# A change to a kernel

A Trainium2 kernel in raw Bass. Each change is traced through the code before it is run; then its result is given, and at the end why.

## The inputs

The reference program's inputs, by name, type and shape:

~~~text
x: float32 [12500, 96]
src: int32 [200000]
dst: int32 [200000]
edge_attr_17: float32 [200000, 17]
L0_gnn_W1: float32 [96, 17]
L0_gnn_b1: float32 [96]
L0_gnn_W2: float32 [96, 96]
L0_gnn_b2: float32 [96]
L0_gnn_Ws: float32 [96, 96]
L0_gnn_bs: float32 [96]
L0_gnn_Wn: float32 [96, 96]
L0_gnn_bn: float32 [96]
L1_gnn_Wp1: float32 [96, 96]
L1_gnn_bp1: float32 [96]
L1_gnn_Ws1: float32 [96, 96]
L1_gnn_Wn1: float32 [96, 96]
L1_gnn_b1: float32 [96]
L1_gnn_Wp2: float32 [96, 96]
L1_gnn_bp2: float32 [96]
L1_gnn_Ws2: float32 [96, 96]
L1_gnn_Wn2: float32 [96, 96]
L1_gnn_b2: float32 [96]
~~~

## The kernel

This version passes the check below. Parts that the changes do not touch are left out, as marked.

~~~python
from contextlib import ExitStack
import numpy as np
import concourse.bass as bass
from concourse import mybir
ALU = mybir.AluOpType
ACT = mybir.ActivationFunctionType
AX = mybir.AxisListType
F32 = mybir.dt.float32
BF16 = mybir.dt.bfloat16
I32 = mybir.dt.int32
F8 = mybir.dt.float8e4
P = 128
N, E, D, ED = 12500, 200000, 96, 17
# ... lines 14 to 19 left out
GQ = 4
# ... lines 21 to 28 left out
SIZES = [C] * ((NBLK - sum(SHORT)) // C) + SHORT
NC = len(SIZES)
assert sum(SIZES) == NBLK and NC % 2 == 0
# ... lines 32 to 47 left out
def start(j):
    return sum(SIZES[:j]) if isinstance(j, int) else j * C
def gathered_blocks(i, s, j):
    return sum(SIZES[s:j:2]) if isinstance(j, int) else i * C
def build_by_partition(nc, memory, signals, src, dst, ea, x_rows, x_pm, xT, w1z, b1, w2a, wsa, wn, wpsa, out):
    def sb(name, shape, dt=F32):
        return memory.enter_context(nc.sbuf_tensor(name, shape, dt))
# ... lines 55 to 145 left out
    h_ready, h_copied, w_ready, msg_done = sem("h_ready"), sem("h_copied"), sem("w_ready"), sem("msg_done")
# ... lines 147 to 173 left out
    def sync_program(sp):
        sp.sem_inc(step_done, 2 * G + 1)
        sp.sem_inc(h_copied, 2)
# ... lines 177 to 204 left out
        for ph in range(3):
# ... lines 206 to 272 left out
        for ph in range(3):
# ... lines 274 to 306 left out
    def tensor_program(pe):
# ... lines 308 to 314 left out
        def hidden(i, s, b, g):
            bank = (s * NG + g) % 2
            pe.wait_ge(h_copied, b * NG + (g + 1))
            nc.tensor.matmul(ps_h[bank][0:D, :], w1z_sb[:, g, :], ea_sb[:, s, :], start=True, stop=True
                             ).then_inc(h_ready, 1)
        def weight(i, s, b, g):
            bank = (s * NG + g) % 2
            pe.wait_ge(h_copied, b * NG + (g + 3))
# ... lines 323 to 352 left out
        for ph in range(3):
# ... lines 354 to 358 left out
            def agg_transposes(i, s, j):
                n = size(j)
                pe.wait_ge(agg_gathered[s], gathered_blocks(i, s, j) * 16 + (ph * sum(SIZES[s::2]) + n) * 16)
# ... lines 362 to 403 left out
    def scalar_program(act):
        act.wait_ge(weights_loaded, 16 * 6)
        act.wait_ge(tables_ready, 2)
        def edge(i, s, b):
            for g in range(-(-steps_of(b) // GQ)):
# ... lines 409 to 411 left out
                nc.scalar.activation(hT[0:D, bank, :], ps_h[bank][0:D, :], ACT.Relu, bias=b1_sb[:, 0:1]
                                     ).then_inc(h_copied, 1)
# ... lines 414 to 418 left out
        for ph in range(3):
            def root(count, j, eps):
# ... lines 421 to 423 left out
                nc.scalar.activation(stat[:, 1, 0:n], of, ACT.Sqrt, bias=eps[:, 0:1]).then_inc(std_ready, 1)
# ... lines 425 to 438 left out
            def copy_products(i, s, j):
# ... lines 440 to 444 left out
                for q in banks:
                    last = nc.scalar.activation(m_sb[:, s, 2 * q:min(2 * q + 2, n), :], ms[q][:, :, 0:D],
                                                ACT.Relu, bias=zero_col[:, 0:1])
# ... lines 448 to 473 left out
    def vector_program(dve):
# ... lines 475 to 497 left out
        v.tensor_scalar(ends_b[:, 0, :], ones[:, 0:D], ends_f[:, 0:1], None, ALU.mult)
        v.tensor_scalar(ends_b[:, 1, :], ones[:, 0:D], ends_f[:, 1:2], None, ALU.mult).then_inc(ends_ready, 1)
# ... lines 500 to 507 left out
        chain(v.tensor_reduce(head_n[:, :], same_first[:, :], AX.X, ALU.add))
        v.tensor_tensor(head_idx[:, :], head_n[:, :], head_base[:, :], ALU.add)
# ... lines 510 to 513 left out
        chain(v.tensor_tensor(pass_row[:, :], whole_row[:, :], cont_row[:, :], ALU.mult))
        for ph in range(3):
            merge = ALU.add if ph == 0 else ALU.max
            def edge(i, s, b):
                steps = steps_of(b)
                dve.wait_ge(step_done, b * G + (ph * T + G + 1))
                v.tensor_scalar(keep_b[:, s, 0:steps], keep[:, bass.ds(b * G, steps)], 0.0, None, ALU.add).then_inc(keep_copied, 1)
# ... lines 521 to 529 left out
                for g in range(steps):
# ... lines 531 to 535 left out
                    if ph == 0 and g % GQ == 0:
                        n, g_end = g // GQ, min(g + GQ, steps)
                        dve.wait_ge(w_ready, b * NG + (n + 3))
                        v.tensor_tensor(flat(ring[:, s, g:g_end]), ps_w[(s * NG + n) % 2][:, 0:(g_end - g) * D],
                                        flat(ring[:, s, g:g_end]), ALU.mult).then_inc(msg_done, 1)
# ... lines 541 to 543 left out
                    v.scalar_tensor_tensor(run[:, s, g, :], before, keep_b[:, s, g:g + 1], ring[:, s, g, :],
                                           ALU.mult, merge).then_inc(step_done, 1)
# ... lines 546 to 550 left out
            v.tensor_tensor_scan(carry[:, 1:P + 1], pass_row[:, :], ps_t[0][0:D, 0:P], 0.0, ALU.mult, merge
                                 ).then_inc(carried, 1)
            dve.wait_ge(carried, ph + 1)
            v.tensor_tensor(carry_in[:, :], cont_row[:, :], carry[:, 0:P], ALU.mult).then_inc(carry_ready, 1)
            if ph == 0:
                dve.wait_ge(hist_summed, 1)
                chain(v.tensor_tensor_scan(nodes_cum[:, :], ones[:, 0:NBLK], ps_ms[1][:, P:P + NBLK], 0.0, ALU.mult, ALU.add))
                chain(v.tensor_tensor(end_a[:, :], nodes_cum[:, :], ps_ms[1][:, P:P + NBLK], ALU.subtract))
                chain(v.tensor_tensor(end_b[:, :], ps_ms[1][:, 0:NBLK], end_a[:, :], ALU.add))
                v.tensor_scalar(end_a[:, :], end_b[:, :], -float(ZROW + 1), None, ALU.add)
                chain(v.tensor_scalar(some[:, :], hist[:, :], 0.0, None, ALU.is_gt))
                chain(v.tensor_tensor(end_b[:, :], end_a[:, :], some[:, :], ALU.mult))
                chain(v.tensor_scalar(end_idx[:, 0:NBLK], end_b[:, :], float(ZROW), None, ALU.add))
# ... lines 564 to 572 left out
            def node(i, s, j):
# ... lines 574 to 580 left out
                def layer_norm(out_ap, count):
# ... lines 582 to 590 left out
                    for c in range(n):
                        last = v.tensor_scalar(out_ap[:, c, :], t1[:, c, :], mean_var[:, c, 0:1], stat[:, 2, c:c + 1],
                                               ALU.subtract, ALU.mult)
                    last.then_inc(node_ready, 1)
                def l2_scale(count):
                    link(v.tensor_tensor(sq[:, 0:n, :], t2[:, 0:n, :], t2[:, 0:n, :], ALU.mult))
                    v.tensor_reduce(stat[:, 0, 0:n], sq[:, 0:n, :], AX.X, ALU.add).then_inc(var_in, 1)
# ... lines 598 to 603 left out
                for c0 in range(0, n, 4):
                    c1 = min(n, c0 + 4)
                    last = v.tensor_tensor(flat(before[:, c0:c1]), ps_o[c0 // 4][:, 0:(c1 - c0) * D],
                                           flat(self_in[:, s, c0:c1]), ALU.add)
                link(last)
                v.memset(scratch[:, 0:1], 0.0).then_inc(o_used, 1)
                if ph == 0:
                    link(v.scalar_tensor_tensor(t1[:, 0:n, :], t1[:, 0:n, :], 0.0, res_in[:, s, 0:n], ALU.max, ALU.add))
                    dve.wait_ge(new_stored[s], i * 16 + 16)
                    layer_norm(node_new[:, s], j + 1)
                elif ph == 1:
                    link(v.tensor_scalar(t2[:, 0:n, :], t1[:, 0:n, :], 0.0, None, ALU.max))
                    l2_scale(j + (NC + 1))
                    v.tensor_tensor(node_new[:, s, 0:n], t2[:, 0:n, :], wide(2), ALU.mult).then_inc(node_ready, 1)
                else:
                    l2_scale(j * 2 + (2 * NC + 1))
                    for c in range(n):
                        last = v.scalar_tensor_tensor(t1[:, c, :], t2[:, c, :], stat[:, 2, c:c + 1], res_in[:, s, c, :],
                                                      ALU.mult, ALU.add)
# ... lines 623 to 633 left out
BEP = (BNB - 1) * BE + P * BGL
B_STEPS = (BNB - 1) * (BG - 1) + BGL - 1
K = 8
BT = BNB // K
assert BT * K == BNB
SLOTS = 4
B_NG = -(-BG // GQ)
B_TILE = 32
assert B_NG * B_TILE <= P and ED <= B_TILE
B_SIZES = [C] * BT
BNC = len(B_SIZES)
assert sum(B_SIZES) == NBLK
K_LOAD, K_SUMS, K_FIRST, K_SECOND, K_THIRD, K_STORE = 2, 3, 4, 5, 6, 7
AGG_ROWS = NP + P
U = 4
ND = K - U
NX = BT * ND
HALO = 48
XT = 3
XS = XT * P
CELLS = NBLK // 2
CQ = 4
CHUNKS = -(-CELLS // CQ)
ABUF = 3
LBUF = 3
UNITS = U + 1
M3_PARTS = [0, 2 * C, 6 * C, 10 * C, 12 * C, NBLK]
CELL_PARTS = [3, 3, 2, 2]
LAST_PARTS = [2, 2, 2, 3]
assert U * sum(CELL_PARTS) + sum(LAST_PARTS) == CELLS
assert NBLK % 2 == 0
def cells_of(u, part):
    at = u * sum(CELL_PARTS) + sum((CELL_PARTS if u < U else LAST_PARTS)[:part])
# ... lines 667 to 672 stand in the diff
    return range(u * CHUNKS // UNITS, (u + 1) * CHUNKS // UNITS)
def unit_chunks_done(u, part):
    return [p for p in range(CHUNKS) if chunk_cells(p)[-1] in cells_of(u, part)]
def cell_bank(cell):
    return 2 if cell == CELLS - 1 else cell % 4
def b_steps(b):
    return BGL if isinstance(b, int) and b == BNB - 1 else BG
def b_groups(b):
    return -(-b_steps(b) // GQ)
def b_tiles(b, g):
    return range(g * GQ, min((g + 1) * GQ, b_steps(b)))
def b_gathers(J, k, b, g):
    n = min((g + 1) * GQ, BG) - g * GQ
    missing = n - len(b_tiles(b, g))
    return J * (16 * n * (K // SLOTS)) + 16 * (n * (k // SLOTS + 1) - missing)
def b_size(j):
    return B_SIZES[j] if isinstance(j, int) else C
def b_blocks(j, per):
    return bass.ds((sum(B_SIZES[:j]) if isinstance(j, int) else j * C) * per, b_size(j) * per)
def build_by_batch(nc, ctx, bounds_f, bounds_i, bounds_ready, fits, regular, regular_ready, src, dst, nxt, prv, far, near,
                   ea, x_rows, x_pm, xT, w1r, b1, w2a, wsa, wn, wpsa, out):
    def sb(name, shape, dt=F32, memory=ctx):
        return memory.enter_context(nc.sbuf_tensor("b_" + name, shape, dt))
# ... lines 696 to 706 left out
    low_tab = nc.dram_tensor("b_low_tab", (NX, CELLS * P), BF16).ap()
    xidx_tab = nc.dram_tensor("b_xidx_tab", (P, NX * XT), I32).ap()
    xrelq_tab = nc.dram_tensor("b_xrelq_tab", (P, NX * XT), BF16).ap()
    xrel_tab = nc.dram_tensor("b_xrel_tab", (NX, XS + 2), BF16).ap()
    src_idx = sb("src_idx", [P, SLOTS, BG], I32)
    ring = sb("ring", [P, SLOTS, BG, D])
    end_rel = sb("end_rel", [P, BNB, BG], BF16)
    keep = sb("keep", [P, BNB, BG])
    head_rel = sb("head_rel", [P, BNB])
    passes = sb("passes", [P, BNB])
    starts = sb("starts", [P, BNB])
    carry_at = sb("carry_at", [P, BNB])
    goes_on = sb("goes_on", [P, BNB])
    keep_b = sb("keep_b", [P, 2, BG])
    iota1 = sb("iota1", [P, P])
    row_i = sb("row_i", [P, 1], I32)
# ... lines 723 to 728 stand in the diff
    hot_carry_x = sb("hot_carry_x", [P, ND, P])
    hot_head = sb("hot_head", [P, 2, P])
    pass_bc = sb("pass_bc", [P, 2, D])
    pass_row = sb("pass_row", [D, P])
    held = sb("held", [D, 2, P + 1])
    held_in = sb("held_in", [P, D])
    head_add = sb("head_add", [P, D])
    rows_out = sb("rows_out", [P, 2, D])
    rows_x = sb("rows_x", [P, ND, D])
    ident = sb("ident", [P, P])
    ones = sb("ones", [P, P])
    far_any = sb("far_any", [P, 2])
    most = sb("most", [P, 1])
    bad = sb("bad", [1, 2])
    regular_f = sb("regular_f", [1, 1])
    agg = sb("agg", [P, C, D])
# ... lines 745 to 765 left out
    with ExitStack() as early:
        iota_i = sb("iota_i", [P, P], I32, early)
        rel = sb("rel", [P, BNB, BG], F32, early)
        w1r_sb = sb("w1r_sb", [B_NG * B_TILE, D], F32, early)
        b1_sb = sb("b1_sb", [D, 1], F32, early)
        w2a_sb = sb("w2a_sb", [D1, D], F32, early)
        before = sb("before", [P, P], F32, early)
        ea_sb = sb("ea_sb", [B_NG * B_TILE, 2, GQ * P], F32, early)
        hT = sb("hT", [D1, B_NG, GQ * P], F32, early)
# ... lines 775 to 813 left out
    a_sb = sb("a_sb", [P, ABUF, 2, ND, CQ * P], BF16)
# ... lines 815 to 817 left out
    low_in = sb("low_in", [P, LBUF, ND, CQ * P], BF16)
# ... lines 819 to 836 left out
    gathered0 = [[sem(f"b_gathered0_{s}_{g}") for g in range(B_NG)] for s in range(SLOTS)]
    gathered1 = [[sem(f"b_gathered1_{s}_{g}") for g in range(B_NG)] for s in range(U)]
# ... lines 839 to 841 left out
    h_ready, h_copied, w_ready, msg_done = sem("b_h_ready"), sem("b_h_copied"), sem("b_w_ready"), sem("b_msg_done")
# ... lines 843 to 856 left out
    low_stored, low_loaded = sem("b_low_stored"), [sem(f"b_low_loaded{i}") for i in range(LBUF)]
    distance_ready, near_made, far_made = sem("b_distance_ready"), sem("b_near_made"), sem("b_far_made")
# ... lines 859 to 879 left out
    def is_int(v, at):
        return isinstance(v, int) and v == at
    def o_banks(ph, j):
        return ps_o_end if ph == 0 and is_int(j, BNC - 1) else ps_o[ph]
    def ms_banks(ph, j):
        return ps_ms_end if ph == 0 and is_int(j, BNC - 1) else ps_ms[ph]
    def begun_before(J, u):
        return is_int(J, 0) and u == 0
    def straight(body, tail, n):
        for J in range(BT):
# ... lines 890 to 892 left out
    def turns(eng, body, tail, n=K):
        for k in range(n):
            body(0, k)
        with eng.Fori(1, BT - 1) as J:
            for k in range(n):
                body(J, k)
        for k in range(n):
            body(BT - 1, k)
        tail()
    def sync_program(sp):
# ... lines 903 to 909 left out
        for to, of in [(dst_i, dst), (nxt_i, nxt), (prv_i, prv), (far_i, far)]:
# ... lines 911 to 918 left out
        for ph in range(3):
# ... lines 920 to 925 left out
        for ph in range(3):
            base, node_base, turn = ph * BNB, ph * BNC, (ph - 1) * BT
# ... lines 928 to 970 left out
            def body_sums(J, k):
                b, s, d = J * K + k, k % SLOTS, J * ND + k // 2
                last = is_int(J, BT - 1)
                for g in range(B_NG):
# ... lines 975 to 978 left out
                if not (last and k >= K - 2):
                    sp.wait_ge(h_ready, b * B_NG + B_NG)
                    sp.dma_start(ea_sb[:, k % 2, :], ea[:, bass.ds(b + 2, 1), :].rearrange("a b c -> a (b c)")
                                 ).then_inc(ea_loaded[k % 2], 16)
                if not is_int(b, 0):
                    store_rows(b - 1, rows_out[:, (k - 1) % 2, :])
                if not is_int(J, 0):
# ... lines 986 to 994 left out
                if k % 2 == 0:
                    if not (last and k == K - 2):
                        if not is_int(d, 0):
                            sp.wait_ge(hots_ready, d)
                        load_near(d + 1, (k // 2 + 1) % 2)
                elif not (last and k == K - 1):
                    if not is_int(d, 0):
                        store_places(d - 1, (k // 2 - 1) % 2)
                    store_low(d)
                if last and k == 3:
                    sp.wait_ge(low_stored, 16 * ND)
                    for g in range(LBUF):
                        load_low(g)
                if last and k in (1, 3, 5):
                    if k == 1:
                        sp.wait_ge(m3_stored, 16 * (BNC - 2) + 16)
                    for i in ((0, 1), (2,), (3,))[k // 2]:
                        load_parts(0, i)
# ... lines 1013 to 1019 stand in the diff
            def load_parts(of, i):
                j0, j1 = M3_PARTS[i:i + 2]
                sp.dma_start(m3_sb[:, j0:j1, :, :], m3_tab[of][:, j0:j1, :, :]).then_inc(m3_loaded[i], 16)
            def next_parts(i):
                sp.wait_ge(cell_ready, (BT - 1) * CELLS + (turn * CELLS + M3_PARTS[i + 1] // 2))
                load_parts(ph, i)
            def load_places(J):
                sp.dma_start(x_idx[:, :], xidx_tab[:, bass.ds(J * (ND * XT), ND * XT)]).then_inc(xidx_loaded, 16)
            def load_runs(J):
                sp.dma_start(x_rows_in[:, :, :],
                             xrel_tab[bass.ds(J * ND, ND), 0:XS + 1].unsqueeze(0).to_broadcast([D, ND, XS + 1])).then_inc(xrow_loaded, 16)
                sp.dma_start(x_rel[:, 0, :], xrelq_tab[:, bass.ds(J * (ND * XT), ND * XT)]).then_inc(xrel_loaded, 16)
                for i in range(ND):
                    sp.dma_start(x_rel[:, 1, i * XT:(i + 1) * XT],
                                 xrel_tab[bass.ds(J * ND + i, 1), 2:2 + XS].rearrange("a (c q) -> q (a c)", c=XT), allow_slow_non_contiguous=True
                                 ).then_inc(xrel_loaded, 16)
            def body_max(J, u):
                last, later = is_int(J, BT - 1), not is_int(J, 0)
# ... lines 1038 to 1047 left out
                for p in unit_chunks(u):
                    g = (J + turn) * CHUNKS + p + ABUF + LBUF
                    if g < 2 * BT * CHUNKS:
                        load_low(g)
                if u < U and more:
                    for g in range(B_NG):
# ... lines 1054 to 1061 left out
                if u == 2 and ph == 1 and not (is_int(J, 0) or is_int(J, 1)):
# ... lines 1063 to 1072 left out
            def tail():
# ... lines 1074 to 1091 left out
                if ph == 0:
                    for g in range(LBUF, LBUF + 2):
# ... lines 1094 to 1103 left out
            if ph == 1:
# ... lines 1105 to 1107 left out
                for g in range(LBUF + 2, ABUF + LBUF):
# ... lines 1109 to 1115 left out
    def gpsimd_program(pool):
# ... lines 1117 to 1134 left out
        for ph in range(1, 3):
            turn = (ph - 1) * BT
            pool.wait_ge(m_stored, 16 * BNC * ph + 16)
            def body_max(J, u):
                later = not is_int(J, 0)
# ... lines 1140 to 1157 left out
    def tensor_program(pe):
# ... lines 1159 to 1165 left out
        for ph in range(3):
            base, node_base, turn = ph * BNB, ph * BNC, (ph - 1) * BT
# ... lines 1168 to 1205 left out
            def weight(b, g):
                pe.wait_ge(h_copied, b * B_NG + (g + 1))
                if not (is_int(b, 0) and g < 2):
                    pe.wait_ge(msg_done, b * B_NG + (g - 1))
# ... lines 1210 to 1213 left out
            def add_up(b, q, s, g):
# ... lines 1215 to 1217 left out
                pe.wait_ge(msg_done, b * B_NG + (g + 1))
                for t in b_tiles(b, g):
                    mm = nc.tensor.matmul(ps_sum[:, 0:D], hot[:, q, t, :], ring[:, s, t, :], start=t == 0,
                                          stop=is_int(b, 0) and t == b_steps(b) - 1)
                if g == b_groups(b) - 1:
                    if not is_int(b, 0):
# ... lines 1224 to 1236 left out
                    mm = nc.tensor.matmul(ps_low[:, 0:3 * XT], hot_q[:, t, :], vals_c[:, t, :, :].rearrange("p v c -> p (v c)"),
                                          start=t == 0, stop=t == BG - 1)
                mm.then_inc(comp_ready, 1)
            def body_sums(J, k):
                b, q, s, d = J * K + k, k % 2, k % SLOTS, J * ND + k // 2
                later, last = not is_int(J, 0), is_int(b, BNB - 1)
                n = b_groups(b)
                for g in range(n):
                    if g + 2 < n:
                        weight(b, g + 2)
                    elif not last:
                        weight(b + 1, g + 2 - n)
                    add_up(b, q, s, g)
                    if g == 0 and later and k in (K_FIRST, K_THIRD):
                        pe.wait_ge(comp_copied, d)
                    if g == 0 and later and k == K_FIRST:
# ... lines 1253 to 1259 stand in the diff
                            products_copied(J - 1)
                        if k % 2:
                            pe.wait_ge(prefix_read, d + 1)
                            pe.wait_ge(low_copied, d + 1)
                        elif not is_int(d, 0):
                            pe.wait_ge(comp_copied, d)
                        hidden(J, k + 1, b + 1)
                if not last:
                    pe.wait_ge(h_copied, b * B_NG + (B_NG + b_groups(b + 1)))
                else:
                    pe.wait_ge(prefix_read, d + 1)
                    pe.wait_ge(low_copied, d + 1)
                if later and k == K_SUMS:
                    sums_turned(J - 1)
                if later and k == K_SECOND:
                    nodes_turned(J - 1)
                if k % 2:
                    pack_places(d)
                else:
                    low_parts(d)
            def dense(J, u, part, of=ph):
                turn = (of - 1) * BT
                unit = J * CELLS + turn * CELLS
                for cell in cells_of(u, part):
                    if cell == CELLS - 1:
                        pe.wait_ge(cell_done, unit + (cell - 1))
                    elif cell >= 4:
                        pe.wait_ge(cell_done, unit + (cell - 3))
                    elif cell == 2 and not (is_int(J, 0) and of == 1):
                        pe.wait_ge(cell_done, unit)
# ... lines 1290 to 1296 stand in the diff
                            pe.wait_ge(m3_loaded[M3_PARTS.index(j)], 16 * of)
                        for part3 in range(3):
                            mm = nc.tensor.matmul(ps_cell[cell_bank(cell)][0:D, :].rearrange("p (s n) -> p s n", s=ND),
                                                  m3_sb[:, j, part3, :], a_sb[:, g % ABUF, h, :, at:at + P],
                                                  start=h == 0 and part3 == 0, stop=h == 1 and part3 == 2)
                    mm.then_inc(cell_ready, 1)
            def row(n, q):
                pe.wait_ge(pass_ready, n + 1)
                nc.tensor.matmul(ps_chain[0:D, ROW], pass_bc[:, q, :], ident[:, :], start=True, stop=True).then_inc(row_ready, 1)
            def extract(n, b, u):
                pe.wait_ge(step_done, n * (BG - 1) + (BG - 1))
                pe.wait_ge(row_copied, n + 1)
                pe.transpose(ps_chain[0:D, LAST], ring[:, u, BG - 1, :], ident[:, :]).then_inc(last_T, 1)
                pe.wait_ge(hot_ready, n + 1)
                pe.wait_ge(rows_ready, b + (base + 1))
                for t in range(BG):
                    mm = nc.tensor.matmul(ps_agg[:, 0:D], hot[:, 0, t, :], ring[:, u, t, :], start=t == 0, stop=t == BG - 1)
# ... lines 1314 to 1359 left out
            def body_max(J, u):
                later, n = not is_int(J, 0), J * U + turn * U + u
# ... lines 1362 to 1400 left out
            def tail():
                if ph:
                    x_turn(BT - 1)
                    x_turn_back(BT - 1)
                    x_extract(BT - 1)
                    x_carry(BT - 1, False)
# ... lines 1407 to 1441 left out
    def scalar_program(act):
# ... lines 1443 to 1445 left out
        for ph in range(3):
            base, node_base, turn = ph * BNB, ph * BNC, (ph - 1) * BT
            def root(count, n, of, eps):
                act.wait_ge(var_in, count)
                nc.scalar.activation(stat[:, 1, 0:n], of, ACT.Sqrt, bias=eps[:, 0:1]).then_inc(std_ready, 1)
# ... lines 1451 to 1473 left out
            def nodes_used(j):
                n = b_size(j)
                halves = [(0, n)] if ph == 0 else [(0, 4), (4, n)]
                for h, (c0, c1) in enumerate(halves):
# ... lines 1478 to 1482 left out
                    for a, z, view in views:
                        last = nc.scalar.activation(m_sb[:, a:z, :], view[:, :, 0:D], ACT.Relu, bias=zero_col[:, 0:1])
# ... lines 1485 to 1491 left out
            def relu(b, g):
                cols = len(b_tiles(b, g)) * P
                act.wait_ge(h_ready, b * B_NG + (g + 1))
                if not is_int(b, 0):
                    act.wait_ge(w_ready, b * B_NG + (g + 1 - B_NG))
                nc.scalar.activation(hT[0:D, g, 0:cols], ps_h[g][0:D, 0:cols], ACT.Relu, bias=b1_sb[:, 0:1]
                                     ).then_inc(h_copied, 1)
# ... lines 1499 to 1502 left out
            def copy_low(d):
                act.wait_ge(low_ready, d + 1)
                if not is_int(d, 0):
                    act.wait_ge(low_stored, d * 16)
                nc.scalar.activation(low_sb[:, :], ps_low[0:CELLS, 0:P], ACT.Copy).then_inc(low_copied, 1)
            def copy_places(d, s):
                act.wait_ge(comp_ready, d + 1)
                if not (is_int(d, 0) or is_int(d, 1)):
# ... lines 1511 to 1513 left out
            def body_sums(J, k):
                b, d = J * K + k, J * ND + k // 2
                later, last = not is_int(J, 0), is_int(b, BNB - 1)
                if later and k == K_FIRST:
                    sums_turned(J - 1)
                if later and k == K_THIRD:
                    nodes_turned(J - 1)
                    nodes_used(J - 1)
                if not last:
                    for g in range(b_groups(b + 1)):
                        relu(b + 1, g)
                if later and k == K_FIRST:
                    first_root(J - 1)
                copy_rows(b, k % 2)
                if k % 2:
                    copy_places(d, k // 2 % 2)
                else:
                    copy_low(d)
            def near_mask(g):
                n = len(chunk_cells(g)) * P
                to = a_sb[:, g % ABUF, 0, :, 0:n]
# ... lines 1535 to 1542 stand in the diff
                for p in unit_chunks_done(u, part):
                    g = (J + turn) * CHUNKS + p + ABUF
                    if g < 2 * BT * CHUNKS:
                        near_mask(g)
            def copy_held(n):
                act.wait_ge(held_T, n + 1)
                nc.scalar.activation(held_in[:, :], ps_chain[:, HELD], ACT.Copy).then_inc(held_copied, 1)
            def copy_heads(n):
                act.wait_ge(head_ready, n + 1)
                nc.scalar.activation(head_add[:, :], ps_chain[:, HEAD], ACT.Copy).then_inc(head_copied, 1)
            def copy_row(n):
                act.wait_ge(row_ready, n + 1)
                nc.scalar.activation(pass_row[:, :], ps_chain[0:D, ROW], ACT.Copy).then_inc(row_copied, 1)
            def x_turned_back(F):
                for i in range(ND):
                    act.wait_ge(x_back, F * ND + (turn * ND + i + 1))
                    nc.scalar.activation(flat(x_ring[:, i * XT:(i + 1) * XT, :]), ps_x[i][:, 0:XT * D], ACT.Copy).then_inc(x_copied, 1)
# ... lines 1560 to 1563 left out
            def body_max(J, u):
                later, n = not is_int(J, 0), J * U + turn * U + u
# ... lines 1566 to 1579 left out
                elif later:
                    x_ends(J - 1)
                if u < U:
                    if not begun_before(J, u):
                        near_masks(J, u, 2)
                    copy_row(n)
                elif later and ph == 2:
                    second_root(J - 1)
                    near_masks(J, u, 2)
                elif later:
                    nodes_turned(J - 1)
                    near_masks(J, u, 2)
                    nodes_used(J - 1)
                else:
                    near_masks(J, u, 2)
                if not begun_before(J, u):
                    near_masks(J, u, 3)
# ... lines 1597 to 1607 stand in the diff
                else:
                    nodes_turned(BNC - 1)
                    nodes_used(BNC - 1)
                    if ph == 0:
                        for g in range(2, ABUF):
                            near_mask(g)
                    for part in range(len(CELL_PARTS)):
                        near_masks(0, 0, part, ph + 1)
            if ph == 0:
                for g in range(B_NG):
                    relu(0, g)
                turns(act, body_sums, tail)
            else:
                straight(body_max, tail, UNITS)
    def vector_program(dve):
        v = nc.vector
        done = [0]
# ... lines 1625 to 1630 left out
        v.memset(zero_col[:, :], 0.0)
        v.memset(one_col[:, :], 1.0)
        v.memset(nodeT[D:D1, :], 1.0)
        v.memset(xT_sb[D:D + 2, :], 1.0)
        v.memset(hot_carry[:, :, :], 0.0)
        v.memset(hot_carry_x[:, :, :], 0.0)
        v.memset(ones_g[:, :], 1.0)
        v.memset(most[:, :], 0.0)
        v.memset(edge_cols[:, :], -1.0)
        v.memset(hT[D:D1, :, :], 1.0).then_inc(consts_set, 1)
        dve.wait_ge(tables_loaded, 64)
        dve.wait_ge(consts_made, 1)
        dve.wait_ge(spread, 1)
        v.tensor_copy(iota1[:, :], iota_i[:, :])
        v.tensor_copy(ps_iota[:, 0:P], iota_i[:, :])
        v.tensor_copy(row_f[:, :], row_i[:, :])
        v.tensor_copy(starts[:, :], ps_sum[:, 0:BNB])
# ... lines 1648 to 1653 stand in the diff
        v.tensor_tensor(head_ends[:, :], dst_i[:, :, 0], nxt_i[:, :, BG - 1], ALU.not_equal)
        v.tensor_tensor(whole[:, :], dst_i[:, :, 0], dst_i[:, :, BG - 1], ALU.is_equal)
        v.tensor_scalar(dst_p[:, :, :], dst_i[:, :, :], 1.0, None, ALU.add)
        dve.wait_ge(spread, 2)
        chain(v.tensor_copy(goes_on[:, :], ps_w[0][:, 0:BNB]))
        v.tensor_tensor(carry_at[:, 1:BNB], starts[:, 1:BNB], starts[:, 0:BNB - 1], ALU.subtract)
        v.tensor_reduce(far_any[:, 1:2], flat(is_far[:, :, :]), AX.X, ALU.max)
        chain(v.tensor_tensor(rel[:, :, :], dst_p[:, :, :], starts[:, :].unsqueeze(2).to_broadcast([P, BNB, BG]),
                              ALU.subtract))
        v.tensor_tensor(passes[:, :], whole[:, :], keep[:, :, 0], ALU.mult)
        v.tensor_tensor(end_rel[:, :, :], rel[:, :, :], is_end[:, :, :], ALU.mult)
        chain(v.tensor_tensor(cont_rel[:, :], rel[:, :, 0], keep[:, :, 0], ALU.mult))
        chain(v.tensor_tensor(head_rel[:, :], cont_rel[:, :], head_ends[:, :], ALU.mult))
        def one_hots(to, at, iota):
            g = at.shape[1]
            return v.tensor_tensor(to, iota[:, 0:P].unsqueeze(1).to_broadcast([P, g, P]),
                                   at.unsqueeze(2).to_broadcast([P, g, P]), ALU.is_equal)
# ... lines 1671 to 1680 left out
        def find_doubles(d, b, s, uses):
# ... lines 1682 to 1685 left out
            v.tensor_scalar(rel_p[:, :], near_dst[:, HALO:], starts[:, bass.ds(b, 1)], 1.0, ALU.subtract, ALU.add)
# ... lines 1687 to 1690 left out
            v.tensor_scalar(hi_p[:, :], hi8_i[:, HALO:], 1.0, None, ALU.add)
            link(v.scalar_tensor_tensor(key[:, :], near_dst, 64.0, hi8_i[:, :], ALU.mult, ALU.add))
# ... lines 1693 to 1697 left out
            v.tensor_reduce(dup_n[:, :], dup[:, :], AX.X, ALU.add).then_inc(dup_ready, 1)
        def hots_of_nodes(d):
            link = prep_linker(d, 4)
            link(v.tensor_scalar(lone[:, :], dup[:, :], -1.0, 1.0, ALU.mult, ALU.add))
            link(v.scalar_tensor_tensor(low_v[:, :], lo_i[:, :], 1.0, lone[:, :], ALU.add, ALU.mult))
            one_hots(hot_n[:, :, :], rel_p[:, :], ps_iota)
        def hots_of_blocks():
            for t in range(BG):
                last = v.tensor_scalar(hot_hi[:, t, :], iota_b[:, :], hi_p[:, t:t + 1], low_v[:, t:t + 1],
                                       ALU.is_equal, ALU.mult)
            last.then_inc(hots_ready, 1)
        def place_doubles(d):
# ... lines 1710 to 1713 left out
            link(v.tensor_tensor_scan(place[:, :], ones_g[:, :], dup[:, :], prefix[:, 0:1], ALU.mult, ALU.add))
            v.tensor_tensor(most[:, :], most[:, :], place[:, BG - 1:BG], ALU.max)
            link(v.tensor_tensor(place1[:, :], place[:, :], dup[:, :], ALU.mult))
            link(v.tensor_scalar(place_q[:, :], place1[:, :], float(P), None, ALU.is_gt))
            link(v.scalar_tensor_tensor(place_c[:, :], place1[:, :], float(2 * P), place_q[:, :], ALU.is_gt, ALU.add))
            v.scalar_tensor_tensor(place_q[:, :], place_c[:, :], float(-P), place1[:, :], ALU.mult, ALU.add)
            for c in range(XT):
                last = v.scalar_tensor_tensor(vals_c[:, :, :, c], place_c[:, :].unsqueeze(2).to_broadcast([P, BG, 3]), float(c),
                                              vals[:, :, :], ALU.is_equal, ALU.mult)
# ... lines 1723 to 1726 left out
        def full_places(d, s):
            dve.wait_ge(comp_copied, d + 1)
            if not (is_int(d, 0) or is_int(d, 1)):
                dve.wait_ge(x_stored, d * 48 - 48)
            v.tensor_copy(xrel_new[:, s, :], comp_sb[:, s, 2, :])
            v.scalar_tensor_tensor(xidx_new[:, s, :], comp_sb[:, s, 0, :], float(2 * P), comp_sb[:, s, 1, :], ALU.mult, ALU.add
                                   ).then_inc(xidx_ready, 1)
        def far_mask(g):
            n = len(chunk_cells(g)) * P
            dve.wait_ge(low_loaded[g % LBUF], 16 * (g // LBUF + 1))
            if g >= ABUF:
                dve.wait_ge(cell_ready, cells_through(g - ABUF))
            v.tensor_scalar(a_sb[:, g % ABUF, 1, :, 0:n], low_in[:, g % LBUF, :, 0:n], far_row[:, 0:1], None, ALU.is_equal
                            ).then_inc(far_made, 1)
        for ph in range(3):
            base, node_base, turn = ph * BNB, ph * BNC, (ph - 1) * BT
            per = BG - 1
            def all_hots(b, q):
                dve.wait_ge(added_up, b + (SLOTS - 1))
                if not is_int(b, 0):
                    v.tensor_scalar(hot_carry[:, q, 0:1], row_f[:, :], carry_at[:, bass.ds(b, 1)], None, ALU.is_equal)
                one_hots(hot[:, q], tiles_of(rel, b), ps_iota).then_inc(sum_hot_ready, 1)
            def message(J, k, b, g):
                s, n = k % SLOTS, len(b_tiles(b, g))
                dve.wait_ge(gathered0[s][g], b_gathers(J, k, b, g))
                dve.wait_ge(w_ready, b * B_NG + (g + 1))
                rows = flat(ring[:, s, g * GQ:g * GQ + n])
                v.tensor_tensor(rows, ps_w[g % 2][:, 0:n * D], rows, ALU.mult).then_inc(msg_done, 1)
# ... lines 1755 to 1772 left out
            def normed(j, link):
                n = b_size(j)
                link(v.reciprocal(stat[:, 2, 0:n], stat[:, 1, 0:n]))
                for c in range(n):
                    last = v.tensor_scalar(node_new[:, c, :], t1[:, c, :], mean_var[:, c, 0:1], stat[:, 2, c:c + 1],
                                           ALU.subtract, ALU.mult)
                last.then_inc(node_ready, 1)
                dve.wait_ge(node_ready, j + (node_base + 1))
            def node_first(j):
# ... lines 1782 to 1784 left out
                if ph == 0:
                    for c0, c1, bank in halves:
                        last = v.scalar_tensor_tensor(flat(t1[:, c0:c1]), bank[:, 0:(c1 - c0) * D], 0.0,
                                                      flat(res_in[:, c0:c1]), ALU.max, ALU.add)
                else:
                    before_relu = t1 if ph == 1 else t2
                    for c0, c1, bank in halves:
                        last = v.tensor_tensor(flat(before_relu[:, c0:c1]), bank[:, 0:(c1 - c0) * D], flat(self_in[:, c0:c1]), ALU.add)
# ... lines 1793 to 1796 left out
                else:
                    if ph == 1:
                        link(v.tensor_scalar(t2[:, 0:n, :], t1[:, 0:n, :], 0.0, None, ALU.max))
                    link(v.tensor_tensor(t1[:, 0:n, :], t2[:, 0:n, :], t2[:, 0:n, :], ALU.mult))
                    v.tensor_reduce(stat[:, 0, 0:n], t1[:, 0:n, :], AX.X, ALU.add).then_inc(var_in, 1)
            def node_second(j):
# ... lines 1803 to 1811 left out
                if ph == 1:
                    v.tensor_tensor(node_new[:, 0:n, :], t2[:, 0:n, :], stat[:, 2, 0:n].unsqueeze(2).to_broadcast([P, n, D]),
                                    ALU.mult).then_inc(node_ready, 1)
                    dve.wait_ge(node_ready, j + (node_base + 1))
                else:
                    for c in range(n):
                        last = v.scalar_tensor_tensor(t1[:, c, :], t2[:, c, :], stat[:, 2, c:c + 1], res_in[:, c, :],
                                                      ALU.mult, ALU.add)
# ... lines 1820 to 1837 left out
            def body_sums(J, k):
                b, d, s = J * K + k, J * ND + k // 2, k // 2 % 2
                later = not is_int(J, 0)
# ... lines 1841 to 1847 left out
                if later and k == K_FIRST:
# ... lines 1849 to 1858 left out
                if b_groups(b) == B_NG:
                    message(J, k, b, 3)
                if k % 2 == 0 and not is_int(d, 0):
                    full_places(d - 1, 1 - s)
                if later and k == K_STORE:
                    splits(J - 1)
            def cells(J, u, part, of=ph):
                turn = (of - 1) * BT
                unit = J * CELLS + turn * CELLS
                for cell in cells_of(u, part):
                    of = ps_cell[cell_bank(cell)][0:D, :]
                    dve.wait_ge(cell_ready, unit + (cell + 1))
                    if cell == 0:
                        v.tensor_copy(acc[:, :], of).then_inc(cell_done, 1)
                    else:
                        dve.wait_ge(cell_done, unit + cell)
                        if cell == CELLS - 1 and not (is_int(J, 0) and of == 1):
# ... lines 1876 to 1882 stand in the diff
                dve.wait_ge(gathered1[u][g], J * (16 * len(tiles)) + 16 * len(tiles) * (turn + 1))
                for t in tiles:
                    if t > 1:
                        dve.wait_ge(step_done, n * per + (t - 1))
                    if t:
                        v.scalar_tensor_tensor(ring[:, u, t, :], ring[:, u, t - 1, :], keep_b[:, u % 2, t:t + 1], ring[:, u, t, :],
                                               ALU.mult, ALU.max).then_inc(step_done, 1)
            def scan(J, n, u):
                q = u % 2
                dve.wait_ge(last_T, n + 1)
                dve.wait_ge(row_copied, n + 1)
                if u:
                    v.tensor_scalar(held[:, q, 0:1], held[:, 1 - q, P:P + 1], 0.0, None, ALU.add).then_inc(held_moved, 1)
                elif is_int(J, 0):
                    v.memset(held[:, q, 0:1], 0.0).then_inc(held_moved, 1)
                else:
                    dve.wait_ge(start_made, J + (ph - 1) * (BT - 1))
                    v.tensor_copy(held[:, q, 0:1], ps[1][0:D, 0:1]).then_inc(held_moved, 1)
                dve.wait_ge(held_moved, n + 1)
                v.tensor_tensor_scan(held[:, q, 1:P + 1], pass_row[:, :], ps_chain[0:D, LAST], held[:, q, 0:1],
                                     ALU.mult, ALU.max).then_inc(scanned, 1)
# ... lines 1904 to 1909 left out
            def x_scans(F):
                dve.wait_ge(x_keep_ready, F + (turn + 1))
                for i in range(ND):
                    dve.wait_ge(x_turned, F * ND + (turn * ND + i + 1))
                    v.tensor_tensor_scan(x_run[:, i, :], x_keep[:, i, :], ps_x[i][0:D, 0:XS], zero_col[0:D, 0:1],
                                         ALU.mult, ALU.max).then_inc(x_scanned, 1)
            def x_carries(F, n):
                for i in range(n):
                    last = v.tensor_scalar(hot_carry_x[:, i, 0:1], row_f[:, :], carry_at[:, bass.ds(F * K + (U + 1 + i), 1)], None,
# ... lines 1919 to 1928 left out
            def end_hots(J, u, b, half):
                tiles = slice(0, BG // 2) if half == 0 else slice(BG // 2, BG)
                if half == 0 and not (is_int(J, 0) and ph == 1 and u == 0):
# ... lines 1932 to 1938 left out
            def x_hots(J):
# ... lines 1940 to 1942 left out
                v.tensor_tensor(x_end[:, :], x_end[:, :], x_rel[:, 0, :], ALU.mult).then_inc(x_step, 1)
                dve.wait_ge(x_step, J * 2 + (2 * turn + 2))
                if not (is_int(J, 0) and ph == 1):
                    dve.wait_ge(x_extracted, J + turn)
                one_hots(hot[:, 1, 0:ND * XT, :], x_end[:, :], iota1).then_inc(x_hot_ready, 1)
            def body_max(J, u):
                later, q = not is_int(J, 0), u % 2
                n, b = J * U + (turn * U + u), J * K + u
                if u < U:
                    if not (is_int(J, 0) and ph == 1 and u < 2):
                        dve.wait_ge(head_ready, J * U + (turn * U + u - 1))
                    v.tensor_scalar(keep_b[:, q, :], tiles_of(keep, b), 0.0, None, ALU.add).then_inc(keep_copied, 1)
                    v.tensor_scalar(hot_head[:, q, :], iota1[:, :], head_rel[:, bass.ds(b, 1)], None, ALU.is_equal)
                    v.tensor_scalar(pass_bc[:, q, :], ones[:, 0:D], passes[:, bass.ds(b, 1)], None, ALU.mult).then_inc(pass_ready, 1)
# ... lines 1957 to 1993 left out
                else:
                    dve.wait_ge(cell_done, J * CELLS + (turn * CELLS + CELLS))
                    v.scalar_tensor_tensor(acc_end[:, 0:1], held[:, 1, P:P + 1], goes_on[0:D, bass.ds(b, 1)], acc_end[:, 0:1],
                                           ALU.mult, ALU.max).then_inc(acc_ended, 1)
                    x_hots(J)
                if u == 0 and later:
                    x_carry(J - 1)
                if 0 < u < U:
                    sum_up(J, n - 1, u - 1)
                if u == U and later:
                    if ph == 2:
                        node_third(J - 1)
            def tail():
                if ph == 0:
                    full_places(NX - 1, (NX - 1) % 2)
                    dve.wait_ge(added_up, BNB + SLOTS)
                    far_mask(0)
# ... lines 2011 to 2017 stand in the diff
                    cells(0, 0, 2, ph + 1)
                    cells(0, 0, 3, ph + 1)
                    return
                x_carries(BT - 1, ND - 1)
                x_scans(BT - 1)
                x_sum_up(BT - 1)
                x_carry(BT - 1)
                if ph == 1:
                    splits(BNC - 2)
                    cells(0, 0, 0, ph + 1)
                    cells(0, 0, 1, ph + 1)
                node_first(BNC - 1)
                node_second(BNC - 1)
                if ph == 2:
                    node_third(BNC - 1)
                else:
# ... lines 2034 to 2040 left out
        v.tensor_scalar(far_any[:, 0:1], most[:, :], float(XS), None, ALU.is_gt).then_inc(bad_ready, 1)
# ... lines 2042 to 2045 left out
        v.scalar_tensor_tensor(regular[:, :], bad[:, 0:1], regular_f[0:1, 0:1], bad[:, 1:2], ALU.mult, ALU.mult
                               ).then_inc(regular_ready, 1)
    return sync_program, gpsimd_program, tensor_program, scalar_program, vector_program
def build(nc, arrays, out):
    with ExitStack() as ctx:
# ... lines 2051 to 2055 left out
        fits = ctx.enter_context(nc.sbuf_tensor("fits", [1, BNB + BT], F32))
        need_i = ctx.enter_context(nc.sbuf_tensor("need_i", [1, BT - 1], I32))
        need = ctx.enter_context(nc.sbuf_tensor("need", [1, BT - 1], F32))
# ... lines 2059 to 2067 left out
        with ExitStack() as memory:
            by_batch = build_by_batch(nc, memory, bounds_f, bounds_i, bounds_ready, fits, regular, regular_ready,
                                      src=arrays["b_src"], dst=arrays["b_dst"], nxt=arrays["b_nxt"], prv=arrays["b_prv"],
                                      far=arrays["b_far"], near=arrays["b_near"], ea=arrays["b_ea"], w1r=arrays["b_w1r"],
# ... lines 2072 to 2093 left out
        def _(pool):
            pool.iota(need_i[:, :], [[C * P, BT - 1]], base=C * P, channel_multiplier=0).then_inc(need_ready, 1)
# ... lines 2096 to 2103 left out
        def _(dve):
# ... lines 2105 to 2114 left out
            v.memset(bounds_f[:, BNB:BNB + 1], float(N))
            chain(v.tensor_copy(need[:, :], need_i[:, :]))
            chain(v.tensor_tensor(width[:, :], bounds_f[:, 1:BNB + 1], bounds_f[:, 0:BNB], ALU.subtract))
            v.memset(fits[:, BNB + BT - 1:BNB + BT], 1.0)
            v.tensor_scalar(fits[:, 0:BNB], width[:, :], float(P), None, ALU.is_le)
            chain(v.tensor_tensor(fits[:, BNB:BNB + BT - 1], bounds_f[:, K + 1:BNB:K], need[:, :], ALU.is_ge))
            v.memset(regular[:, :], 0).then_inc(bounds_ready, 1)
            run(dve, 4)
def kernel(**inputs):
# ... lines 2124 to 2147 left out
        full, last = np.split(x, [(BNB - 1) * BE])
        full = full.reshape((BNB - 1, P, BG) + x.shape[1:])
        last = last.reshape((1, P, BGL) + x.shape[1:])
        last = np.concatenate([last, np.repeat(last[:, :, -1:], BG - BGL, 2)], 2)
        return np.concatenate([full, last]).swapaxes(0, 1).reshape((P, BNB * BG) + x.shape[1:])
    b_dst = rows(a["dst"], BEP, NP)
    b_ea = np.concatenate([by_batch(rows(a["edge_attr_17"], BEP)).reshape(P, BNB, BG, ED),
                           np.zeros((P, BNB, B_NG * GQ - BG, ED), f32)], 2)
    b_ea = b_ea.reshape(P, BNB, B_NG, GQ, ED).transpose(2, 4, 1, 3, 0).reshape(B_NG, ED, BNB, GQ * P)
    b_ea = np.concatenate([b_ea, np.zeros((B_NG, B_TILE - ED, BNB, GQ * P), f32)], 1).reshape(B_NG * B_TILE, BNB, GQ * P)
    b_w1r = np.zeros((B_NG, B_TILE, D), f32)
    b_w1r[:, 0:ED] = a["L0_gnn_W1"].T
    b_w1r = b_w1r.reshape(B_NG * B_TILE, D)
    far = np.concatenate([np.full(HALO + 1, -1, i32), b_dst[:E - HALO - 1], np.full(BEP - E, -1, i32)])
# ... lines 2162 to 2172 left out
    arrays = {"src": src, "dst": dst, "ea": ea, "x_pm": x_pm, "xT": rows(x, TURNS * CS * P).T, "w1z": w1z,
# ... lines 2174 to 2176 left out
              "b_far": by_batch(far), "b_near": b_near}
# ... lines 2178 to 2185 left out
~~~

## The check

Each version is built for the chip and then run in the instruction-level simulator with its race detector on. The run must end, and the outputs must be finite and agree with the reference within bounds. A version can fail by a data race, a semaphore race, a deadlock, NaN or inf, wrong values, a read of memory that it has not written, or a refusal by the build. The simulator fills memory that was never written with NaN and refuses most reads of bytes that still belong to an earlier tile. The race detector takes semaphore waits and drains, with what follows from them, as order. Queue order serves between TensorE's matmuls and transposes, except in the row-tile case below; on another engine it does not order a compute instruction's write after an earlier compute instruction's read, whatever the distance. It also counts as data races, when nothing orders them, two engines on one PSUM bank and 32-partition quadrant, reads included; two matmuls from different row tiles of one tiling mode into one bank and quadrant; and two Pool instructions in which different Q7 cores both read or both write the same 16 partitions, the cores being counted from each operand's start partition. A wait on an engine's compute instruction covers its earlier compute instructions. Most reads of SBUF or PSUM bytes last written under another tensor's name are refused, padding included.

## Change 1, to the kernel above

~~~diff
--- before.py
+++ after.py
@@ -667,6 +667,10 @@
     return range(at, at + (CELL_PARTS if u < U else LAST_PARTS)[part])
 def chunk_cells(g):
     return range(g % CHUNKS * CQ, min((g % CHUNKS + 1) * CQ, CELLS))
+def far_by_scalar(g):
+    return g % CHUNKS % 3 == 2
+def far_by_vector(g):
+    return sum(1 for i in range(g + 1) if not far_by_scalar(i))
 def cells_through(g):
     return g // CHUNKS * CELLS + chunk_cells(g)[-1] + 1
 def unit_chunks(u):
@@ -723,6 +727,7 @@
     row_f = sb("row_f", [P, 1])
     far_row = sb("far_row", [P, 1])
     minus_low = sb("minus_low", [P, 1])
+    minus_far = sb("minus_far", [P, 1])
     one_col = sb("one_col", [P, 1])
     hot = sb("hot", [P, 2, BG, P])
     hot_carry = sb("hot_carry", [P, 2, P])
@@ -1013,7 +1018,7 @@
             def load_low(g):
                 if g >= LBUF:
                     sp.wait_ge(near_made, g - LBUF + 1)
-                    sp.wait_ge(far_made, g - LBUF + 1)
+                    sp.wait_ge(far_made, far_by_vector(g - LBUF))
                 J, n, at = g // CHUNKS % BT, len(chunk_cells(g)) * P, chunk_cells(g)[0] * P
                 sp.dma_start(low_in[:, g % LBUF, :, 0:n],
                              low_tab[J * ND:(J + 1) * ND, at:at + n].unsqueeze(0).to_broadcast([P, ND, n])).then_inc(low_loaded[g % LBUF], 16)
@@ -1253,7 +1258,7 @@
                         sums_used(J - 1)
                     if g == 0 and later and k == K_THIRD:
                         nodes_used(J - 1)
-                    if g == 1 and not last:
+                    if g == (1 if k in (K_FIRST, K_THIRD) else 0) and not last:
                         if later and k == K_FIRST:
                             pe.wait_ge(o_used, J)
                         if later and k == K_THIRD:
@@ -1290,7 +1295,7 @@
                     g, at = (J + turn) * CHUNKS + cell // CQ, cell % CQ * P
                     if cell % CQ == 0:
                         pe.wait_ge(near_made, g + 1)
-                        pe.wait_ge(far_made, g + 1)
+                        pe.wait_ge(far_made, far_by_vector(g))
                     for h in range(2):
                         j = 2 * cell + h
                         if j in M3_PARTS and is_int(J, 0):
@@ -1535,8 +1540,15 @@
                 act.wait_ge(low_loaded[g % LBUF], 16 * (g // LBUF + 1))
                 if g >= ABUF:
                     act.wait_ge(cell_ready, cells_through(g - ABUF))
+                by_far = sum(1 for i in range(g) if far_by_scalar(i))
                 nc.scalar.activation(to, low_in[:, g % LBUF, :, 0:n], ACT.Abs, bias=minus_low[:, 0:1]).then_inc(distance_ready, 1)
-                act.wait_ge(distance_ready, g + 1)
+                if far_by_scalar(g):
+                    far = a_sb[:, g % ABUF, 1, :, 0:n]
+                    nc.scalar.activation(far, low_in[:, g % LBUF, :, 0:n], ACT.Abs, bias=minus_far[:, 0:1]).then_inc(distance_ready, 1)
+                    act.wait_ge(distance_ready, g + by_far + 2)
+                    nc.scalar.activation(far, far, ACT.Relu, bias=one_col[:, 0:1], scale=-1.0)
+                else:
+                    act.wait_ge(distance_ready, g + by_far + 1)
                 nc.scalar.activation(to, to, ACT.Relu, bias=one_col[:, 0:1], scale=-1.0).then_inc(near_made, 1)
             def near_masks(J, u, part, of=ph):
                 turn = (of - 1) * BT
@@ -1597,11 +1609,12 @@
             def tail():
                 if ph == 0:
                     near_mask(0)
-                    near_mask(1)
                 if ph:
                     x_turned_back(BT - 1)
                     x_ends(BT - 1)
                 sums_turned(BNC - 1)
+                if ph == 0:
+                    near_mask(1)
                 first_root(BNC - 1)
                 if ph == 2:
                     second_root(BNC - 1)
@@ -1648,6 +1661,7 @@
         chain(v.tensor_tensor(keep[:, :, :], dst_i[:, :, :], prv_i[:, :, :], ALU.is_equal))
         v.tensor_scalar(far_row[:, :], row_f[:, :], float(P + 1), None, ALU.add)
         v.tensor_scalar(minus_low[:, :], row_f[:, :], -1.0, -1.0, ALU.mult, ALU.add)
+        v.tensor_scalar(minus_far[:, :], row_f[:, :], -1.0, float(-P - 1), ALU.mult, ALU.add)
         v.tensor_copy(iota_b[:, :], iota1[:, 0:CELLS])
         v.tensor_tensor(is_far[:, :, :], dst_i[:, :, :], far_i[:, :, :], ALU.is_equal)
         v.tensor_tensor(is_end[:, :, :], dst_i[:, :, :], nxt_i[:, :, :], ALU.not_equal)
@@ -1876,7 +1890,7 @@
                             dve.wait_ge(acc_turned, J + turn)
                         v.tensor_tensor(acc_end[:, :] if cell == CELLS - 1 else acc[:, :], of, acc[:, :], ALU.max).then_inc(cell_done, 1)
                     g = (J + turn) * CHUNKS + cell // CQ + ABUF
-                    if cell == chunk_cells(g - ABUF)[-1] and g < 2 * BT * CHUNKS:
+                    if cell == chunk_cells(g - ABUF)[-1] and g < 2 * BT * CHUNKS and not far_by_scalar(g):
                         far_mask(g)
             def steps(J, u, n, g):
                 tiles = b_tiles(None, g)
@@ -2011,7 +2025,6 @@
                     far_mask(1)
                     node_first(BNC - 1)
                     node_second(BNC - 1)
-                    far_mask(2)
                     cells(0, 0, 0, ph + 1)
                     cells(0, 0, 1, ph + 1)
                     splits(BNC - 1)
~~~

### Trace

**1. The hunks, in order.**
- New helpers `far_by_scalar` (`g % CHUNKS % 3 == 2`) and `far_by_vector` (the number of chunks up to and including g that are not ScalarE's).
- New SBUF column `minus_far` [P,1], fp32.
- SP `load_low`: the `far_made` threshold becomes `far_by_vector(g - LBUF)`.
- TensorE `body_sums`: `hidden(J, k + 1, b + 1)` and its waits move from g == 1 to g == 0, except for k = 4 and 6.
- TensorE `dense`: the `far_made` threshold becomes `far_by_vector(g)`.
- ScalarE `near_mask`: two extra activations for ScalarE chunks, and new `distance_ready` counts.
- ScalarE tail: `near_mask(1)` moves to after `sums_turned(BNC - 1)`.
- VectorE: writes `minus_far`; skips `far_mask` for ScalarE chunks in `cells`; drops `far_mask(2)` from the tail.

**2. Constants.** The asserts give C = 7, NBLK = 98, CELLS = 49, CHUNKS = 13, BT = 14, K = 8, ND = 4 and UNITS = 5. ScalarE takes chunk positions 2, 5, 8 and 11. Every caller passes Python integers: `straight` unrolls, and `tail` uses literals. So g is always an integer.

**3. `far_made` counts.** VectorE runs far_mask(0) and far_mask(1), then in `cells` at each chunk end runs g = p + 3 unless that chunk is ScalarE's. The order is 0, 1, 3, 4, 6, 7, 9, 10, 12, 13, 14, 16, and so on. After g = 4 the count is 4, and far_by_vector(4) = 4. After g = 13 it is 10: nine in 0..12, and position 0 of the next turn makes ten. For g = 2, `dense` waits `far_made` ≥ 2 and `near_made` ≥ 3. At the very last chunk (position 12, VectorE's) the two sides also agree. No count overshoots.

**4. Is ScalarE's far half complete when TensorE reads it?** The far Relu has no increment, but the near Relu after it on the same engine does `.then_inc(near_made, 1)`. A wait on an engine's compute instruction covers its earlier compute instructions, so `near_made` ≥ g + 1 covers both halves.

**5. `distance_ready` counts.** g = 0: wait 1. g = 1: wait 2. g = 2: by_far = 0, increments reach 4, and the wait is 2 + 0 + 2 = 4. g = 3: by_far = 1, increments reach 5, wait 5. g = 5: by_far = 1, start 6, reach 8, wait 8. g = 15: by_far = 4 (2, 5, 8, 11), start 19, reach 21, wait 15 + 4 + 2 = 21. The waits match and lie on the sole incrementing engine. Both Abs results are therefore landed before the in-place Relus read them.

**6. Reuse of `a_sb` and `low_in`.** The far write into slot g % 3 comes after `act.wait_ge(cell_ready, cells_through(g - ABUF))`. TensorE had itself waited for the old far writer before those matmuls, so write after write and write after read are both ordered when the writer changes engine (g = 14 by VectorE, slot 2, over g = 11 by ScalarE). `load_low(g)` waits `near_made` ≥ g - 2, which covers ScalarE's extra read of `low_in`; a VectorE reader is covered by `far_by_vector(g - 3)`. VectorE's skipped waits on `low_loaded` lower no later threshold, as ScalarE still gates successive loads.

**7. Values and operands.** `minus_far` = -row - 129 is the negative of `far_row` = row + 129, and the function is relu(1 - |x - row - 129|). Integers to 256 are exact in bf16, so the mask is exactly 1 on equality and 0 elsewhere, as `is_equal` gave. The Trainium skill describes ACTIVATE as func(scale * in + bias) with a [128,1] bias allowed and fp32 inside, so `scale=-1.0` with `one_col` is legal. `minus_far` is written next to `minus_low`, after a `chain` that follows the write of `row_f`, and is first read in ph 0's tail, long after later VectorE increments ScalarE depends on. The local name `far` shadows the DRAM argument inside `near_mask` only.

**8. `hidden` one group earlier: PSUM and hT.** Does ps_h still hold block b's values? Iteration b - 1 ended with `pe.wait_ge(h_copied, b * B_NG + (B_NG + b_groups(b + 1)))` in its own b, so all Relus of block b are done before iteration b starts; ps_h is free at g == 0. hT[3] is still needed by `weight(b, 3)`, now issued after `hidden`; `relu(b + 1, 3)` waits `w_ready` ≥ 4b + 4, which only that weight supplies. The guard waits (`prefix_read`, `low_copied`, `comp_copied`) move with `hidden`. For k = 4 and 6, where `sums_used` or `nodes_used` fill banks, `o_used` and `products_copied` stay at g == 1.

**9. Can the earlier waits form a cycle?** At odd k, TensorE waits `prefix_read` ≥ d + 1 after issuing weights only through (b, 2). If VectorE needed `message(J, k, b, 3)` before its prefix read, this would hang. The printed end of VectorE's `body_sums` has message 3 followed only by `full_places` and `splits`; the prefix scan in `place_doubles` must be called in the left-out lines before it. Messages 0 to 2 need weights 0 to 2, and of VectorE's messages `weight(b, 2)` needs only `msg_done` 4b + 1. `low_copied` d + 1 comes from ScalarE's k - 1 iteration. At even k, `comp_copied` d likewise comes from k - 1. The waits of the left-out lines ahead of `place_doubles` cannot be checked.

**10. `ea_sb`.** Block b + 1's slot is loaded in SP's iteration b - 1, after `h_ready` for b - 1. SP's printed earlier stores and loads hang on work of iterations before b, so moving the reader within iteration b closes no visible loop. SP refills that slot only after `h_ready` shows the reads finished.

**11. Tail of ph 0.** `near_made` 2 now follows `sums_turned(BNC - 1)`. SP's `load_low(4)` waits for it. A hang would require SP to issue the data that `sums_turned` depends on after `load_low(4)`; the surrounding SP lines are left out, and the printed ones show no such order. VectorE reaches cell 4 (chunk 1) only after `node_second`, by which time `near_mask(1)` has run. `near_mask(2)` was already placed after `nodes_used`, and TensorE needs chunk 2 only from cell 8.

**12. Memory under `a_sb`.** It is allocated after `early` closes, so slot 2's far half may overlay early tensors. ScalarE now writes it after `nodes_turned(BNC - 1)` and `nodes_used(BNC - 1)`, which follow VectorE's last node work and TensorE's last products, hence those engines' earlier reads. DMA readers there are in left-out lines.

**13. Weighing.** No printed line yields a certain fault. The riskiest new access is `hidden` at g == 0 writing ps_h; the end-of-iteration `h_copied` wait and the moved guard waits close it. The remaining risk is a hang through left-out lines on VectorE or in SP's tail. The forecast is a pass.

Verdict before the run: it passes the check (chance of passing: 83 in 100).

### Result

The version failed with a data race.

~~~text
PsumBankConflict: PSUM bank conflict (core 0): PE WRITE(b_ps3) and the earlier Activation READ(b_ps3) both use PSUM bank 3, partitions 0-31, and nothing orders them: the earlier instruction is Activation instruction #4 and engine PE is only synchronized with Activation instructions through #3.
Prior Instruction I-31602 : ACT Activation wait:S[b_h_ready]>=4 out=[dt.float32@b_hT_set+1536:[[2048, 96], [1, 256]]] in=[dt.float32@b_ps3_set:[[512, 96], [1, 256]], dt.float32@b_b1_sb_set:[[1, 96], [1, 1]], 1, 0] func=ActivationFunctionType.Relu  update:S[b_h_copied]++1
Current Instruction I-12807 :  PE Matmult out=[dt.float32@b_ps3_set:[[512, 96], [1, 256]]] in=[dt.float32@b_ea_sb_set+98816:[[1024, 17], [1, 256]], dt.float32@b_w1r_sb_set+9216:[[96, 17], [1, 96]]] start_tensor_calc=True stop_tensor_calc=True tile_size=(32, 128) tile_position=(96, 0)  update:S[b_h_ready]++1
~~~

## Trying a fix

The later access is a TensorE matmul into `b_ps3` on row tile 96, columns 0-255, with weights at `w1r_sb`: the fourth group of `hidden`. The earlier one is ScalarE instruction #4, the Relu reading `b_ps3` after `b_h_ready` >= 4: `relu(0, 3)`. TensorE is synchronized only through #3.

The new `if g == (1 if k in (K_FIRST, K_THIRD) else 0) and not last:` sets it off. Before `hidden(0, 1, 1)` only `weight(0, 2)` has run, waiting `h_copied` >= 3; at g == 1 `weight(0, 3)` had waited for 4. Step 8's end-of-iteration wait covers block b from iteration b - 1, and block 0 has none.

A repair must supply `h_copied` >= `B_NG` for block 0. A guard beside the other waits does so and keeps the early `hidden`. Both later blocks' g == 0 and the g == 1 cases are covered.

~~~diff
--- before.py
+++ after.py
@@ -1260,4 +1260,6 @@
                         nodes_used(J - 1)
                     if g == (1 if k in (K_FIRST, K_THIRD) else 0) and not last:
+                        if is_int(b, 0):
+                            pe.wait_ge(h_copied, B_NG)
                         if later and k == K_FIRST:
                             pe.wait_ge(o_used, J)
~~~

The wait orders all four Relus of block 0 before block 1's hidden matmuls. It cannot hang on those Relus: ScalarE issues them before `turns`, and they need only block 0's hidden products. `b` is the integer 0 only in the first call, so the loop body is unchanged. The remaining risk is a fault this one hid, likely in the ph 0 tail, where `near_mask(1)` moved and left-out SP lines decide the order. A pass is expected. Chance of passing: 83 in 100.

The patched version passed the check.

The run confirms that order on the fourth Relu of block 0 was what lacked; nothing ran on a chip. The patch cures the fault and keeps the early `hidden`. Its wait is wider than the message requires: block 1's first three hidden matmuls now also wait for `relu(0, 3)`, though it reads only the last group's bank. One sentence above is too strong: `weight(0, 2)` was not the only weight that had run, since `body_sums` issues block 0's weights only from group 2 on and left-out lines must issue the first two; their waits ask for a lower count. A wait before `add_up` at block 0 would serve too. No hunk was tested alone.

## Why change 1 failed

The check requires an order between two engines on one PSUM bank and 32-partition quadrant, reads included. Before the change `weight(0, 3)`, issued at g == 1, stood ahead of `hidden(0, 1, 1)` in TensorE's queue and supplied it.

A chip can be harmed (not run): the Trainium skill's PSUM page reports `PSUM_COLLISION` and wrong data for overlapping access, and an early matmul would replace values not yet read.

The trace in hindsight. Step 8 went wrong: "Iteration b - 1 ended with `pe.wait_ge(h_copied, b * B_NG + (B_NG + b_groups(b + 1)))` in its own b, so all Relus of block b are done before iteration b starts". The general index was never run at the first trip.

The printed code pointed to it, though the body of `hidden` and TensorE's lines before the loop are left out; that no wait there covers `relu(0, 3)` is shown by the message. ScalarE handles block 0 outside the loop, in `for g in range(B_NG): relu(0, g)`. Step 8 did note that `weight(b, 3)` is "now issued after `hidden`", but drew only the consequence for `hT[3]`, not the loss of its wait.

Step 13 repeated the error by naming that wait as what closes the riskiest access. The counts in steps 3 and 5 recount correctly. The hang risk in steps 9 and 11 did not appear in the patched version.

To carry over. When an access is moved earlier in a pipelined loop, list the waits it moves ahead of and recount the semaphore at the first trip, where no previous iteration has supplied the closing wait.
